# A change to a kernel

A Trainium2 kernel in raw Bass. Each change is traced through the code before it is run; then its result is given, and at the end why.

## The inputs

From the reference program:

~~~python
kernel_name = 'mk_conv_preact_d2_conv_nhwc384_r4_37ca4e'
~~~

The reference program's inputs, by name, type and shape:

~~~text
x: float32 [32, 56, 56, 96]
L0_conv_qkv_w: float32 [288, 96]
L0_conv_qkv_b: float32 [288]
L0_conv_proj_w: float32 [96, 96]
L0_conv_proj_b: float32 [96]
L0_conv_rel_table: float32 [169, 12]
~~~

## The kernel

This version passes the check below. Parts that the changes do not touch are left out, as marked.

~~~python
from contextlib import ExitStack
import numpy as np
import concourse.bass as bass
from concourse import mybir
F32 = mybir.dt.float32
BF16 = mybir.dt.bfloat16
ALU = mybir.AluOpType
ACT = mybir.ActivationFunctionType
AX = mybir.AxisListType
IMAGES, SIDE, C = 32, 56, 96
WIN, SHIFT, HEADS = 7, 3, 12
L = WIN * WIN
D = C // HEADS
UNITS = SIDE // WIN
PAIRS = SIDE // WIN // 2
STEPS = UNITS * PAIRS
TOK = UNITS * L
HQ = 4
HG = HEADS // HQ
HP = HEADS // 2
HALF = HEADS // 2 * L
SC = HEADS * L
VC = 2 * (D + 1)
GRP = 3
EPS = 1e-5
TINY = 1e-36
ROWS2 = 2 * SIDE
TILES = 4
PW = SIDE + 4
GROUPS = SIDE // (2 * TILES)
GTOK = TILES * ROWS2
ALL_UNITS = IMAGES * UNITS
ALL_STEPS = IMAGES * STEPS
ALL_GROUPS = IMAGES * GROUPS
LOADS = UNITS
LOAD_AT, FILL_AT, STATS_AT, HIGH_AT, LOW_AT = -78, -50, -49, -27, -27
QK_AT, V_AT, O_AT, TURN_O_AT, PROJ_AT, X1_AT, X1_STATS_AT = -15, 0, 6, 7, 8, 9, 11
STAGE_AT = -10
QK_AHEAD, X_AHEAD = (1 - QK_AT) // 4, (2 - FILL_AT) // 4
Y_AT, PAIR_AT, FOUR_AT, BOX_AT = 45, 46, 47, 48
SQ_AT, DEEP_AT, WIDE_AT, RATIO_AT, OUT_AT, STORE_AT = 49, 50, 51, 52, 53, 54
NORM1 = dict(aggr=-21, mean=-20, dev=-20, var=-19, root=-19, scale=-18, weights=-16, high=-16, fold=-15)
NORM2 = dict(aggr=39, mean=40, dev=40, var=41, root=41, scale=42)
FIRST_SLOT, END_SLOT = LOAD_AT, STEPS * (IMAGES - 1) + 4 * GROUPS + STORE_AT
K_ID, K_ROLL, K_BAND, K_GRP = 0, 128, 240, 336
K_MASK = 432
K_HALF = K_MASK + 4 * L
K_WIDE = K_HALF + 2
QN = 64 + L
K_PICK = K_WIDE + ROWS2
K_N = K_PICK + QN
def shape_constants():
    k = np.zeros((128, K_N), np.float32)
    k[:, K_ID:K_ID + 128] = np.eye(128)
    for j in range(2 * SIDE):
        k[j // SIDE * SIDE + (j % SIDE + SHIFT) % SIDE, K_ROLL + j] = 1
    for c in range(C):
        k[max(0, c - 10):min(C, c + 10), K_BAND + c] = 1
# ... lines 59 to 68 left out
    for last_row in range(2):
        for last_col in range(2):
            for w in range(2):
# ... lines 72 to 74 left out
                if last_col and w == 1:
                    cut |= region[1][:, None] != region[1][None, :]
                at = K_MASK + (2 * last_row + last_col) * L
                k[64 * w:64 * w + L, at:at + L] = np.where(cut, -100.0, 0.0)
    for h in range(2):
        k[64 * h:64 * h + L, K_HALF + h] = 1
    return k
def units(s, at):
    k = s - at
    return [k // 4] if k % 4 == 0 and 0 <= k // 4 < ALL_UNITS else []
def images(s, at):
    k = s - at
    return [k // STEPS] if k % STEPS == 0 and 0 <= k // STEPS < IMAGES else []
def group_of(k):
    m, v = divmod(k - DEEP_AT // 4, UNITS)
    return GROUPS * m + v if 0 <= m < IMAGES and v < GROUPS else None
def groups(s, at):
    k = s - at
    if k % 4:
        return []
    g = group_of(k // 4 + DEEP_AT // 4)
    return [] if g is None else [g]
def steps(j):
    return [j] if 0 <= j < ALL_STEPS else []
def build(nc, x, wT, bias_row, pT, pb_row, flipped, consts, out):
    ctx = ExitStack()
    with ctx:
        def sb(name, shape, dt=F32):
            return ctx.enter_context(nc.sbuf_tensor(name, shape, dt))
        def psum(name, shape):
            return ctx.enter_context(nc.psum_tensor(name, shape, F32))
        def signal(name):
            return ctx.enter_context(nc.semaphore(name))
        K = sb("K", [128, K_N])
        ident = K[:, K_ID:K_ID + 128]
        roll = K[:, K_ROLL:K_ROLL + 2 * SIDE]
        band = K[0:C, K_BAND:K_BAND + C]
        group = K[0:C, K_GRP:K_GRP + C]
        half_of = K[:, K_HALF:K_HALF + 2]
        pick = K[0:QN, K_PICK:K_PICK + QN]
        wide_count = K[0:ROWS2, K_WIDE:K_WIDE + ROWS2]
        WT = sb("WT", [C + 1, 3 * C])
        DG = sb("DG", [C + 1, C + 1])
        WH = sb("WH", [C + 1, 2 * C], BF16)
        WL = sb("WL", [C + 1, 2 * C], BF16)
        WHV = [sb(f"WHV{i}", [C + 1, C], BF16) for i in range(2)]
        WLV = [sb(f"WLV{i}", [C + 1, C], BF16) for i in range(2)]
        PT = sb("PT", [C + 1, C])
        table = [sb(f"table{i}", [128, SC]) for i in range(4)]
        tok_in = [sb(f"tok_in{i}", [2 * SIDE, 4, C]) for i in range(LOADS)]
        X = [sb(f"X{i}", [C, UNITS * TOK]) for i in range(2)]
        XH = sb("XH", [C + 1, UNITS * TOK + 16], BF16)
        XL = sb("XL", [C + 1, UNITS * TOK + 16], BF16)
        qn = [[sb(f"qn{p}{i}", [C, 2 * TOK], BF16) for i in range(2)] for p in "hl"]
        kn = [[sb(f"kn{p}{i}", [C, 2 * TOK], BF16) for i in range(2)] for p in "hl"]
        QS = [sb(f"QS{i}", [128, HG, 2 * TOK + 16], BF16) for i in range(2)]
        KS = sb("KS", [128, HG, 2 * TOK], BF16)
        KE = [sb(f"KE{i}", [128, HEADS, 2 * TOK], BF16) for i in range(2)]
        V = [sb(f"V{i}", [128, UNITS, HP, 2, D + 1]) for i in range(2)]
        T = [sb(f"T{i}", [128, HEADS, 64]) for i in range(4)]
        MX = [sb(f"MX{i}", [128, HEADS]) for i in range(4)]
        P32 = [sb(f"P32{i}", [128, HEADS, L]) for i in range(3)]
        bias_raw = P32[0][:, :, :].rearrange("p h k -> p (h k)").rearrange("p (k h) -> p k h", h=HEADS)
        rden = sb("rden", [128, PAIRS * HEADS])
        O = [sb(f"O{i}", [128, PAIRS, C]) for i in range(2)]
        OT = sb("OT", [C + 1, TOK])
        X1 = [sb(f"X1{i}", [C, SIDE * SIDE + 8]) for i in range(2)]
        Y = sb("Y", [C, 2 * TILES, PW])
# ... lines 143 to 146 left out
        SQ = sb("SQ", [C, GTOK])
# ... lines 148 to 160 left out
        pO = psum("pO", [128, 512])
        bankA, bankB, bankC = (psum(f"pM{i}", [128, 512]) for i in range(3))
        consts_in = signal("consts_in")
        bias_in = signal("bias_in")
        pool_fills = signal("pool_fills")
        dve_fills = signal("dve_fills")
        ones_ended = signal("ones_ended")
# ... lines 168 to 177 left out
        q_made = signal("q_made")
        k_made = signal("k_made")
# ... lines 180 to 197 left out
        x1_made = signal("x1_made")
        x1_stats = signal("x1_stats")
# ... lines 200 to 203 left out
        PE_LINKS, ACT_LINKS = (3, 2), (14, 11)
        folded = signal("folded")
# ... lines 206 to 220 left out
        def win_order(ap):
            return ap.rearrange("c (w i j) -> c i w j", w=UNITS, i=WIN)
        def image_rows(first, h2, tiles):
            rows = [(first + h2 + 2 * t + SHIFT) % SIDE for t in range(tiles)]
            cut = [t for t in range(1, tiles) if rows[t] < rows[t - 1]]
            edges = [0] + cut + [tiles]
            return [(a, b - a, rows[a]) for a, b in zip(edges[:-1], edges[1:])]
        def unit_runs(u):
            return [(h2, run) for h2 in range(2) for run in image_rows(WIN * u, h2, 4 - h2)]
        def store_runs(v):
            return [(h2, run) for h2 in range(2) for run in image_rows(2 * TILES * v, h2, TILES)]
        def loads_before(U):
            return 16 * sum(len(unit_runs(u % UNITS)) for u in range(U % LOADS, U + 1, LOADS))
        def stores_before(G):
            return 16 + 16 * sum(len(store_runs(k % GROUPS)) for k in range(G % 2, G, 2))
# ... lines 236 to 238 left out
        def _(sp):
            def load(U):
                m, u = divmod(U, UNITS)
                if U >= LOADS:
                    sp.wait_ge(xT_made, U - LOADS + 1)
                for h2, (t, n, row) in unit_runs(u):
                    src = x[m][row:row + 2 * n - 1:2, :, :].rearrange("t w c -> w t c")
                    sp.dma_start(tok_in[U % LOADS][SIDE * h2:SIDE * h2 + SIDE, t:t + n, :], src
                                 ).then_inc(loaded[U % LOADS], 16)
            def stage(S):
                b = S % 2
                sp.wait_ge(kl_made, 2 * S + 2)
                if S:
                    sp.wait_ge(staged, 16 * (3 * HG + HQ) * S)
                for r, part in enumerate((0, 0, 1)):
                    for gq in range(HG):
                        sp.dma_start(KS[r:128:4, gq, :], kn[part][b][32 * gq:32 * gq + 32, :]
                                     ).then_inc(k_stacked, 16)
                sp.wait_ge(ql_made, 2 * S + 2)
                if S >= 2:
                    sp.wait_ge(scores_made, 2 * PAIRS * (S - 1))
                for r, part in enumerate((0, 1, 0)):
                    for gq in range(HG):
                        sp.dma_start(QS[b][r:128:4, gq, 0:2 * TOK], qn[part][b][32 * gq:32 * gq + 32, :]
                                     ).then_inc(staged, 16)
                sp.wait_ge(k_stacked, 16 * 3 * HG * (S + 1))
                for i in range(HQ):
                    rows = slice(32 * i, 32 * i + 32)
                    sp.dma_start(KE[b][rows, i::HQ, :], KS[rows, :, :]).then_inc(staged, 16)
            def store(G):
                m, v = divmod(G, GROUPS)
                sp.wait_ge(out_made, G + 1)
                for h2, (t, n, row) in store_runs(v):
                    dst = out[m][row:row + 2 * n - 1:2, :, :].rearrange("t w c -> w t c")
                    sp.dma_start(dst, tok_out[G % 2][SIDE * h2:SIDE * h2 + SIDE, t:t + n, :]
                                 ).then_inc(stored[G % 2], 16)
            sp.dma_start(K[:, :], consts).then_inc(consts_in, 16)
            for U in range(UNITS):
                load(U)
            sp.dma_start(WT[0:C, :], wT).then_inc(consts_in, 16)
            sp.dma_start(WT[C:C + 1, :], bias_row).then_inc(consts_in, 16)
            sp.dma_start(PT[0:C, :], pT).then_inc(consts_in, 16)
            sp.dma_start(PT[C:C + 1, :], pb_row).then_inc(consts_in, 16)
            for i in range(2):
                sp.dma_start(tok_out[i][0:1, 0, :], pb_row).then_inc(stored[i], 16)
            sp.wait_ge(pool_fills, 1)
            for q in range(L):
                i, j = q // WIN, q % WIN
                src = flipped[WIN - 1 - i:2 * WIN - 1 - i, WIN - 1 - j:2 * WIN - 1 - j, :]
                sp.dma_start(bias_raw[q:q + 65:64, :, :].rearrange("p (i j) h -> p i (j h)", i=WIN),
                             src.rearrange("(o i) j h -> o i (j h)", o=1).broadcast_to([2, WIN, WIN * HEADS])
                             ).then_inc(bias_in, 16)
            sp.wait_ge(dve_fills, len(scores_operands))
            for s in range(FIRST_SLOT, END_SLOT + 1):
                for U in units(s, LOAD_AT):
                    if U >= UNITS:
                        load(U)
                for U in units(s, STAGE_AT - 4):
                    if U % 2:
                        stage(U // 2)
                for G in groups(s, STORE_AT):
                    store(G)
            for i in range(2):
                sp.wait_ge(stored[i], stores_before(ALL_GROUPS + (ALL_GROUPS - i) % 2))
        @block.tensor
        def _(pe):
            def turn_x(U):
                pe.wait_ge(loaded[U % LOADS], loads_before(U))
                k = U - X_AHEAD
                if k >= 0:
                    pe.wait_ge(v_kept, 2 * (k + 1))
                elif U:
                    pe.wait_ge(x_kept, U)
                for t in range(4):
                    n = 2 * SIDE if t < 3 else SIDE
                    mm = pe.transpose(bankA[0:C, 2 * SIDE * t:2 * SIDE * t + n], tok_in[U % LOADS][0:n, t, :],
                                      roll[0:n, 0:n])
                mm.then_inc(xT_made, 1)
            def project(dst, col, u, done):
                xs = slice(TOK * u, TOK * u + TOK)
                pe.matmul(dst[0:C, 0:TOK], WH[:, col:col + C], XH[:, xs], start=True, stop=False)
                pe.matmul(dst[0:C, 0:TOK], WH[:, col:col + C], XL[:, xs], start=False, stop=False)
                pe.matmul(dst[0:C, 0:TOK], WL[:, col:col + C], XH[:, xs], start=False, stop=True
                          ).then_inc(done, 1)
            def qk(U):
                m, u = divmod(U, UNITS)
                if u == 0:
                    pe.wait_ge(folded, 2 * m + 1)
                pe.wait_ge(xl_made, U + 1)
                if U >= QK_AHEAD + 2:
                    pe.wait_ge(x1_made, U - QK_AHEAD - 1)
                elif U:
                    pe.wait_ge(ql_made, U)
                project(bankB, 0, u, q_made)
                G = group_of(U - QK_AHEAD - 1)
                if G is not None:
                    pe.wait_ge(out_made, G + 1)
                elif U:
                    pe.wait_ge(kl_made, U)
                project(bankC, C, u, k_made)
            def values(U):
                m, u = divmod(U, UNITS)
                if u == 0:
                    pe.wait_ge(folded, 2 * m + 2)
                pe.wait_ge(xl_made, min(U + 2, ALL_UNITS) if u < UNITS - 1 else U + 1)
                if U >= 2:
                    pe.wait_ge(o_kept, U - 1)
                else:
                    pe.wait_ge(x_kept, U + X_AHEAD)
                for w in range(2):
                    for p in range(PAIRS):
                        at = TOK * u + L * (2 * p + w)
                        xh, xl = XH[:, at:at + 64], XL[:, at:at + 64]
                        col = (2 * p + w) * C // 2
                        for part, (lhs, rhs) in enumerate(((xh, WHV), (xh, WLV), (xl, WHV))):
                            for h in range(2):
                                wv = rhs[m % 2][:, :].rearrange("c (a h d) -> c a h d", h=2, d=D)
                                mm = pe.matmul(bankA[64 * h:64 * h + 64, col:col + C // 2], lhs, wv[:, :, h, :],
                                               start=(part == 0), stop=(part == 2))
                mm.then_inc(v_made, 1)
            def scores(j):
                U, p = divmod(j, PAIRS)
                u = U % UNITS
                if j % (2 * PAIRS) == 0:
                    pe.wait_ge(staged, 16 * (3 * HG + HQ) * (U // 2 + 1))
                if j:
                    pe.wait_ge(biased, j)
                Q, E = QS[u // 2 % 2], KE[u // 2 % 2]
                for w in range(2):
                    at = TOK * (u % 2) + L * (2 * p + w)
                    for gq, h0, h1 in ((0, 0, 4), (1, 4, 6), (1, 6, 8), (2, 8, 12)):
                        bank, col = divmod(h0 * L, HALF)
                        mm = pe.matmul(pS[64 * w:64 * w + 64, bank, col:col + (h1 - h0) * L],
                                       Q[:, gq, at:at + 64], E[:, h0:h1, at:at + L], start=True, stop=True)
                mm.then_inc(scores_made, 1)
            def turn_scores(j):
                pe.wait_ge(shifted, j + 1)
                if j:
                    pe.wait_ge(p_made, j)
                for h in range(HP):
                    c, at = divmod(h, HP // 2)
                    mm = pe.transpose(pP[:, c, QN * at:QN * at + QN], T[j % 4][0:QN, 2 * h:2 * h + 2, :], pick)
                mm.then_inc(turned, 1)
            def times_v(j):
                U, p = divmod(j, PAIRS)
# ... lines 384 to 388 left out
                for h in range(HP):
                    col = VC * (HP * p + h)
                    for w in range(2):
                        mm = pe.matmul(pO[64 * w:64 * w + L, col:col + VC], P32[j % 3][:, 2 * h + w, :],
                                       V[U % 2][:, 2 * p + w, h, :, :], start=True, stop=True)
                mm.then_inc(pv_made, 1)
            def turn_o(U):
                pe.wait_ge(o_made, U + 1)
                if U + 1 + X_AHEAD < ALL_UNITS:
                    pe.wait_ge(x_kept, U + 2 + X_AHEAD)
                elif U + 1 < ALL_UNITS:
                    pe.wait_ge(v_kept, 2 * (U + 2))
                else:
                    pe.wait_ge(o_kept, U)
                for p in range(PAIRS):
                    mm = pe.transpose(bankA[0:C, QN * p:QN * p + QN], O[U % 2][0:QN, p, :], pick)
                mm.then_inc(oT_made, 1)
            def project_o(U):
                pe.wait_ge(o_kept, U + 1)
                G = group_of(U + 1)
                if G is not None:
                    pe.wait_ge(ratio_made, G + 1)
                elif U + 1 + QK_AHEAD < ALL_UNITS:
                    pe.wait_ge(ql_made, U + 2 + QK_AHEAD)
                pe.matmul(bankB[0:C, 0:TOK], PT[:, :], OT[:, :], start=True, stop=True).then_inc(proj_made, 1)
            def norm_mean(m, which):
                pe.wait_ge(norm_aggr[which], m + 1)
                wait_for_values(m, which, "mean")
                pe.matmul(bankA[0:C, 0:1], group, mv[which][:, 0:1], start=True, stop=True
                          ).then_inc(norm_pe[which], 1)
            def norm_variance(m, which):
                pe.wait_ge(norm_act[which], ACT_LINKS[which] * m + 3)
                pe.matmul(bankA[0:C, 0:1], group, g[which][:, V2:V2 + 1], start=True, stop=True
                          ).then_inc(norm_pe[which], 1)
            def norm_weights(m):
                pe.wait_ge(norm_act[0], ACT_LINKS[0] * m + 12)
                wait_for_values(m, 0, "weights")
                pe.matmul(bankA[0:C + 1, 0:3 * C], DG[:, :], WT[:, :], start=True, stop=True
                          ).then_inc(norm_pe[0], 1)
            def wait_for_values(m, which, link):
                for U in units(STEPS * m + (NORM1, NORM2)[which][link], V_AT):
                    pe.wait_ge(v_kept, 2 * U + 2)
            def wait_for_statistics(s):
                for m in images(s - 1, NORM1["var"]):
                    pe.wait_ge(norm_act[0], ACT_LINKS[0] * m + 5)
                for m in images(s - 1, NORM2["var"]):
                    pe.wait_ge(norm_act[1], ACT_LINKS[1] * m + 5)
                for m in images(s - 2, NORM1["weights"]):
                    pe.wait_ge(folded, 2 * m + 2)
            def deep_squares(G):
                k = STEPS * (G // GROUPS) // 4 + G % GROUPS + DEEP_AT // 4
# ... lines 440 to 446 left out
                for t in range(TILES):
                    mm = pe.matmul(bankB[0:ROWS2, C * t:C * t + C], SQ[:, ROWS2 * t:ROWS2 * t + ROWS2], band,
                                   start=True, stop=True)
                mm.then_inc(csq_made, 1)
            def wide_squares(G):
                pe.wait_ge(csq_kept, G + 1)
                pe.matmul(bankB[0:ROWS2, 0:TILES * C], wide_count, csq[:, :], start=True, stop=True
                          ).then_inc(den_made, 1)
            def deep_y(G):
                k = STEPS * (G // GROUPS) // 4 + G % GROUPS + DEEP_AT // 4
                pe.wait_ge(ybox2_made, G + 1)
                if k + QK_AHEAD < ALL_UNITS:
                    pe.wait_ge(kl_made, k + QK_AHEAD + 1)
                else:
                    pe.wait_ge(out_made, G)
                for t in range(TILES):
                    mm = pe.matmul(bankC[0:ROWS2, C * t:C * t + C], ybox2[:, ROWS2 * t:ROWS2 * t + ROWS2], band,
                                   start=True, stop=True)
                mm.then_inc(num_made, 1)
            def turn_x1(G):
                m, v = divmod(G, GROUPS)
                pe.wait_ge(numt_made, G + 1)
                for t in range(TILES):
                    at = ROWS2 * (TILES * v + t)
                    mm = pe.transpose(bankC[0:ROWS2, C * t:C * t + C], X1[m % 2][0:C, at:at + ROWS2],
                                      ident[0:C, 0:C])
                mm.then_inc(x1T_made, 1)
            pe.wait_ge(consts_in, 16 * 5)
            pe.wait_ge(dve_fills, len(scores_operands) + 1)
# ... lines 476 to 508 left out
        def _(act):
            act.preload_act_table_set("natural_log_exp_and_others")
            def keep_x(U):
                m, u = divmod(U, UNITS)
                act.wait_ge(xT_made, U + 1)
                if U >= 2 * UNITS:
                    act.wait_ge(x1_made, U - 2 * UNITS + 1)
                src = bankA[0:C, 0:TOK].rearrange("c (i w j) -> c i w j", i=WIN, w=UNITS)
                act.activation(win_order(X[m % 2][:, TOK * u:TOK * u + TOK]), src, ACT.Copy).then_inc(x_kept, 1)
            def high_qk(U):
                b, s = U // 2 % 2, slice(TOK * (U % 2), TOK * (U % 2) + TOK)
                act.wait_ge(q_made, U + 1)
                if U >= 4:
                    act.wait_ge(staged, 16 * (3 * HG + HQ) * (U // 2 - 1))
                act.activation(qn[0][b][:, s], bankB[0:C, 0:TOK], ACT.Copy).then_inc(qh_made, 1)
                act.wait_ge(k_made, U + 1)
                act.activation(kn[0][b][:, s], bankC[0:C, 0:TOK], ACT.Copy).then_inc(kh_made, 1)
            def keep_v(U):
                act.wait_ge(v_made, U + 1)
                if U >= 2:
                    act.wait_ge(pv_made, PAIRS * (U - 1))
                for h in range(2):
                    ps = slice(64 * h, 64 * h + L)
                    act.activation(V[U % 2][ps, :, :, h, 0:D],
                                   bankA[ps, 0:PAIRS * C].rearrange("p (w a d) -> p w a d", w=UNITS, d=D), ACT.Copy
                                   ).then_inc(v_kept, 1)
            def exponentials(j):
                act.wait_ge(turned, j + 1)
                if j >= 3:
                    act.wait_ge(pv_made, j - 2)
                src = pP[:, :, 0:3 * QN].rearrange("p c (a q) -> p c a q", q=QN)[:, :, :, 0:2 * L]
                act.activation(P32[j % 3][:, :, :].rearrange("p (c a w) q -> p c a (w q)", c=2, w=2), src, ACT.Exp
                               ).then_inc(p_made, 1)
            def keep_o(U):
                act.wait_ge(oT_made, U + 1)
                if U:
                    act.wait_ge(proj_made, U)
                src = bankA[0:C, 0:PAIRS * QN].rearrange("c (a q) -> c a q", q=QN)[:, :, 0:2 * L]
                act.activation(OT[0:C, :].rearrange("c (a q) -> c a q", q=2 * L), src, ACT.Copy
                               ).then_inc(o_kept, 1)
            def norm_link(m, which, k, ins):
                ins.then_inc(norm_act[which], 1)
                act.wait_ge(norm_act[which], ACT_LINKS[which] * m + k)
            def norm_deviation(m, which):
                gw = g[which]
                act.wait_ge(norm_pe[which], PE_LINKS[which] * m + 1)
                norm_link(m, which, 1, act.activation(gw[:, MINUS_MEAN:MINUS_MEAN + 1], bankA[0:C, 0:1], ACT.Copy,
                                                      scale=-1.0))
                norm_link(m, which, 2, act.activation(gw[:, DEV:DEV + 1], bankA[0:C, 0:1], ACT.Identity,
                                                      scale=-1.0, bias=mv[which][:, 0:1]))
                norm_link(m, which, 3, act.activation(gw[:, V2:V2 + 1], gw[:, DEV:DEV + 1], ACT.Identity,
                                                      scale=gw[:, DEV:DEV + 1], bias=mv[which][:, 1:2]))
            def norm_root(m, which):
                gw = g[which]
                act.wait_ge(norm_pe[which], PE_LINKS[which] * m + 2)
                norm_link(m, which, 4, act.activation(gw[:, VE:VE + 1], bankA[0:C, 0:1], ACT.Identity,
                                                      bias=epsilon[:, 0:1]))
                norm_link(m, which, 5, act.activation(gw[:, LN:LN + 1], bankA[0:C, 0:1], ACT.Ln,
                                                      bias=epsilon[:, 0:1]))
            def norm_scale(m, which):
                gw = g[which]
                def col(i):
                    return gw[:, i:i + 1]
                norm_link(m, which, 6, act.activation(col(R0), col(LN), ACT.Exp, scale=-0.5))
                norm_link(m, which, 7, act.activation(col(SQR), col(R0), ACT.Square))
                norm_link(m, which, 8, act.activation(col(SQV), col(SQR), ACT.Identity, scale=col(VE)))
                norm_link(m, which, 9, act.activation(col(NW), col(SQV), ACT.Identity, scale=-0.5,
                                                      bias=one_half[:, 0:1]))
                if which and m:
                    act.wait_ge(sq_made, GROUPS * m)
                norm_link(m, which, 10, act.activation(col(RS), col(R0), ACT.Identity, scale=col(NW)))
                if which:
                    norm_link(m, 1, 11, act.activation(col(NB), col(MINUS_MEAN), ACT.Identity, scale=col(RS)))
                else:
                    norm_link(m, 0, 11, act.activation(DG[0:C, C:C + 1], col(MINUS_MEAN), ACT.Identity,
                                                       scale=col(RS)))
                    norm_link(m, 0, 12, act.activation(DG[0:C, 0:C], ident[0:C, 0:C], ACT.Identity, scale=col(RS)))
            def high_weights(m):
                act.wait_ge(norm_pe[0], PE_LINKS[0] * m + 3)
                if m:
                    act.wait_ge(k_made, UNITS * m)
                norm_link(m, 0, 13, act.activation(WH[:, :], bankA[0:C + 1, 0:2 * C], ACT.Copy))
                if m >= 2:
                    act.wait_ge(v_made, UNITS * (m - 1))
                norm_link(m, 0, 14, act.activation(WHV[m % 2][:, :], bankA[0:C + 1, 2 * C:3 * C], ACT.Copy))
            def normalise(G):
                m, v = divmod(G, GROUPS)
                x1 = X1[m % 2][:, GTOK * v:GTOK * v + GTOK].rearrange("c (r w) -> c r w", w=SIDE)
                if v == 0:
                    act.wait_ge(wrapped, (UNITS + 1) * (m + 1))
                if G:
                    act.wait_ge(ybox_step, 3 * G)
                act.activation(Y[:, :, 2:2 + SIDE], x1, ACT.Identity,
                               bias=g[1][:, NB:NB + 1], scale=g[1][:, RS:RS + 1]).then_inc(y_made, 1)
            def square(G):
                m, v = divmod(G, GROUPS)
                if G:
                    act.wait_ge(csq_made, G)
                act.activation(SQ[:, :], X1[m % 2][:, GTOK * v:GTOK * v + GTOK], ACT.Square,
                               bias=g[1][:, NB:NB + 1], scale=g[1][:, RS:RS + 1]).then_inc(sq_made, 1)
            def square_box(G):
                act.wait_ge(ybox_step, 3 * G + 3)
                if G:
                    act.wait_ge(num_made, G)
                act.activation(ybox2[:, :], ybox[:, :], ACT.Square).then_inc(ybox2_made, 1)
            def keep_squares(G):
                act.wait_ge(csq_made, G + 1)
                if G:
                    act.wait_ge(den_made, G)
                act.activation(csq[:, :], bankB[0:ROWS2, 0:TILES * C], ACT.Copy).then_inc(csq_kept, 1)
            def invert(G):
                act.wait_ge(den_made, G + 1)
                if G:
                    act.wait_ge(numt_made, G)
                act.activation(rd[:, :], bankB[0:ROWS2, 0:TILES * C], ACT.Ln, bias=tiny[0:ROWS2, 0:1]
                               ).then_inc(ln_made, 1)
                act.wait_ge(ln_made, G + 1)
                act.activation(rd[:, :], rd[:, :], ACT.Exp, scale=-1.0).then_inc(rd_made, 1)
            act.wait_ge(ones_ended, 1)
            act.wait_ge(dve_setup, 3)
            for s in range(FIRST_SLOT, END_SLOT + 1):
                for U in units(s, V_AT):
                    keep_v(U)
                for G in groups(s, SQ_AT):
                    square(G)
                for G in groups(s, Y_AT):
                    normalise(G)
                for U in units(s, FILL_AT):
                    keep_x(U)
                for U in units(s, TURN_O_AT):
# ... lines 639 to 659 left out
        def _(dve):
            def add_bias(j):
                U, p = divmod(j, PAIRS)
                dve.wait_ge(scores_made, j + 1)
                if j >= 4:
                    dve.wait_ge(turned, j - 3)
                tab = table[2 * (U % UNITS == UNITS - 1) + (p == PAIRS - 1)]
                dve.tensor_tensor(T[j % 4][:, :, 0:L].rearrange("p (b h) k -> p b h k", b=2),
                                  pS[:, :, 0:HALF].rearrange("p b (h k) -> p b h k", k=L),
                                  tab[:, :].rearrange("p (b h k) -> p b h k", b=2, k=L), ALU.add
                                  ).then_inc(biased, 1)
            def maximum(j):
                dve.wait_ge(biased, j + 1)
                dve.tensor_reduce(MX[j % 4][:, :], T[j % 4][:, :, 0:L],
                                  AX.X, ALU.max).then_inc(maxed, 1)
            def low_q(U):
                b, s = U // 2 % 2, slice(TOK * (U % 2), TOK * (U % 2) + TOK)
                dve.wait_ge(qh_made, U + 1)
                dve.tensor_tensor(qn[1][b][:, s], bankB[0:C, 0:TOK], qn[0][b][:, s], ALU.subtract
                                  ).then_inc(ql_made, 1)
            def low_k(U):
                b, s = U // 2 % 2, slice(TOK * (U % 2), TOK * (U % 2) + TOK)
                dve.wait_ge(kh_made, U + 1)
                dve.tensor_tensor(kn[1][b][:, s], bankC[0:C, 0:TOK], kn[0][b][:, s], ALU.subtract
                                  ).then_inc(kl_made, 1)
            got = pO[:, 0:PAIRS * HP * VC].rearrange("p (a d) -> p a d", d=D + 1)
            def invert_sums(U):
                dve.wait_ge(pv_made, PAIRS * U + PAIRS)
                if U:
                    dve.wait_ge(o_made, U)
                dve.reciprocal(rden[:, :], got[:, :, D]).then_inc(rden_made, 1)
            def divide_o(U):
                dve.wait_ge(rden_made, U + 1)
                if U >= 2:
                    dve.wait_ge(oT_made, U - 1)
                dve.tensor_tensor(O[U % 2][:, :, :].rearrange("p a (h d) -> p (a h) d", d=D), got[:, :, 0:D],
                                  rden[:, :].unsqueeze(2).broadcast_to([128, PAIRS * HEADS, D]), ALU.mult
                                  ).then_inc(o_made, 1)
            def add_residual(U):
                m, u = divmod(U, UNITS)
                dve.wait_ge(proj_made, U + 1)
                if m >= 2:
                    dve.wait_ge(x1T_made, GROUPS * (m - 2) + min(u, GROUPS - 1) + 1)
                dst = X1[m % 2][0:C, TOK * u + SHIFT:TOK * u + SHIFT + TOK].rearrange("c (i w j) -> c i w j", i=WIN, j=WIN)
                src = bankB[0:C, 0:TOK].rearrange("c (w i j) -> c i w j", w=UNITS, i=WIN)
                dve.tensor_tensor(dst, src, win_order(X[m % 2][:, TOK * u:TOK * u + TOK]), ALU.add
                                  ).then_inc(x1_made, 1)
            def stats_of_x1(U):
                m, u = divmod(U, UNITS)
                dve.wait_ge(x1_made, U + 1)
                dve.bn_stats(stats[1][:, u, :], X1[m % 2][0:C, TOK * u + SHIFT:TOK * u + SHIFT + TOK]
                             ).then_inc(x1_stats, 1)
            def stats_of_x(U):
                m, u = divmod(U, UNITS)
                dve.wait_ge(x_kept, U + 1)
                dve.bn_stats(stats[0][:, u, :], X[m % 2][:, TOK * u:TOK * u + TOK]).then_inc(x_stats, 1)
            def norm_mean(m, which):
                dve.wait_ge((x_stats, x1_stats)[which], UNITS * (m + 1))
                if m:
                    dve.wait_ge(norm_act[which], ACT_LINKS[which] * m)
                dve.bn_aggr(mv[which][:, :], stats[which][:, :, :].rearrange("c u s -> c (u s)")
                            ).then_inc(norm_aggr[which], 1)
            def fold(m):
                dve.wait_ge(norm_act[0], ACT_LINKS[0] * m + 14)
                dve.tensor_tensor(WL[:, :], bankA[0:C + 1, 0:2 * C], WH[:, :], ALU.subtract).then_inc(folded, 1)
                dve.tensor_tensor(WLV[m % 2][:, :], bankA[0:C + 1, 2 * C:3 * C], WHV[m % 2][:, :], ALU.subtract
                                  ).then_inc(folded, 1)
            def scale_squares(G):
                dve.wait_ge(rd_made, G + 1)
                dve.scalar_tensor_tensor(out=bankB[0:ROWS2, 0:TILES * C], in0=bankB[0:ROWS2, 0:TILES * C], scalar=TINY,
                                         in1=rd[:, :], op0=ALU.add, op1=ALU.mult).then_inc(dent_made, 1)
            def scale_boxes(G):
                dve.wait_ge(num_made, G + 1)
                if G:
                    dve.wait_ge(out_made, G)
                dve.scalar_tensor_tensor(out=numt[:, :], in0=bankC[0:ROWS2, 0:TILES * C], scalar=TINY,
                                         in1=rd[:, :], op0=ALU.add, op1=ALU.mult).then_inc(numt_made, 1)
            def ratio(G):
                dve.wait_ge(dent_made, G + 1)
                dve.wait_ge(numt_made, G + 1)
                dve.scalar_tensor_tensor(out=numt[:, :], in0=bankB[0:ROWS2, 0:TILES * C], scalar=-2.0, in1=numt[:, :],
                                         op0=ALU.add, op1=ALU.mult).then_inc(ratio_made, 1)
            def result(G):
                dve.wait_ge(x1T_made, G + 1)
                dve.wait_ge(ratio_made, G + 1)
                dve.wait_ge(stored[G % 2], stores_before(G))
                dve.tensor_tensor(tok_out[G % 2][:, :, :].rearrange("p t c -> p (t c)"),
                                  bankC[0:ROWS2, 0:TILES * C], numt[:, :], ALU.subtract).then_inc(out_made, 1)
            def setup_link(k, ins):
                ins.then_inc(dve_setup, 1)
                dve.wait_ge(dve_setup, k)
            def make_tables():
                dve.wait_ge(bias_in, 16 * L)
                setup_link(8, dve.tensor_copy(table[0][:, :].rearrange("p (h k) -> p h k", h=HEADS),
                                              bias_raw[:, :, :].rearrange("p k h -> p h k")))
                for i, t in enumerate((3, 2, 1, 0)):
                    mask = K[:, K_MASK + L * t:K_MASK + L * t + L].unsqueeze(1).broadcast_to([128, HEADS, L])
                    setup_link(9 + i, dve.tensor_tensor(
                        table[t][:, :].rearrange("p (h k) -> p h k", h=HEADS),
                        table[0][:, :].rearrange("p (h k) -> p h k", h=HEADS), mask, ALU.add))
# ... lines 760 to 765 left out
            dve.memset(epsilon[:, :], EPS).then_inc(dve_setup, 1)
            dve.memset(one_half[:, :], 1.5).then_inc(dve_setup, 1)
            setup_link(4, dve.tensor_scalar(WT[:, 0:C], WT[:, 0:C], float(D) ** -0.5, None, ALU.mult))
            for b in range(2):
                setup_link(5 + b, dve.tensor_copy(
                    V[b][:, :, :, :, D].rearrange("p w a h -> p (w a) h"),
                    half_of.unsqueeze(1).broadcast_to([128, UNITS * HP, 2])))
            setup_link(7, dve.tensor_copy(DG[C:C + 1, :], K[C:C + 1, K_ID:K_ID + C + 1]))
            for s in range(FIRST_SLOT, END_SLOT + 1):
                if s == -2:
                    make_tables()
                for m in images(s, NORM1["fold"]):
                    fold(m)
                for j in steps(s + 1):
                    add_bias(j)
                for U in units(s, X1_AT):
                    add_residual(U)
                for U in units(s, QK_AT + 1):
                    low_k(U)
                for U in units(s, STATS_AT):
                    stats_of_x(U)
                for j in steps(s + 1):
                    maximum(j)
                for G in groups(s, RATIO_AT):
                    scale_squares(G)
                    scale_boxes(G)
                    ratio(G)
                for G in groups(s, OUT_AT):
                    result(G)
                for U in units(s, QK_AT):
                    low_q(U)
                for U in units(s, O_AT):
                    invert_sums(U)
                    divide_o(U)
                for U in units(s, X1_AT):
                    if U % UNITS == UNITS - 1:
                        stats_of_x1(U)
                for U in units(s, X1_STATS_AT):
                    if U % UNITS < UNITS - 1:
                        stats_of_x1(U)
                for m in images(s, NORM1["aggr"]):
                    norm_mean(m, 0)
                for m in images(s, NORM2["aggr"]):
                    norm_mean(m, 1)
        @block.gpsimd
        def _(pool):
            def high_x(U):
                m, u = divmod(U, UNITS)
                s = slice(TOK * u, TOK * u + TOK)
                pool.wait_ge(x_kept, U + 1)
                if m:
                    pool.wait_ge(v_made, U - UNITS + 1)
                pool.tensor_copy(XH[0:C, s], X[m % 2][:, s]).then_inc(xh_made, 1)
            def low_x(U):
                m, u = divmod(U, UNITS)
                s = slice(TOK * u, TOK * u + TOK)
                pool.wait_ge(xh_made, U + 1)
                pool.tensor_tensor(XL[0:C, s], X[m % 2][:, s], XH[0:C, s], ALU.subtract).then_inc(xl_made, 1)
            def pairs_of_y(G):
                pool.wait_ge(y_made, G + 1)
                pool.tensor_tensor(y2[:, :, 0:SIDE + 3], Y[:, :, 0:SIDE + 3], Y[:, :, 1:SIDE + 4], ALU.add
                                   ).then_inc(ybox_step, 1)
            def fours_of_y(G):
                pool.wait_ge(ybox_step, 3 * G + 1)
                pool.tensor_tensor(y4[:, :, :], y2[:, :, 0:SIDE], y2[:, :, 2:SIDE + 2], ALU.add
                                   ).then_inc(ybox_step, 1)
            def box(G):
                pool.wait_ge(ybox_step, 3 * G + 2)
                if G:
                    pool.wait_ge(ybox2_made, G)
                pool.tensor_tensor(ybox[:, :].rearrange("c (r w) -> c r w", w=SIDE), y4[:, :, :],
                                   Y[:, :, 4:SIDE + 4], ALU.add).then_inc(ybox_step, 1)
            def wrap(U):
# ... lines 839 to 842 left out
                if U:
                    pool.wait_ge(wrapped, (UNITS + 1) * m + u)
                n = WIN if u < UNITS - 1 else WIN - 1
                pool.tensor_copy(of_row[:, WIN * u:WIN * u + n, 0:SHIFT], after[:, WIN * u:WIN * u + n, 0:SHIFT]
                                 ).then_inc(wrapped, 1)
                if n < WIN:
                    end = SIDE * SIDE
                    pool.wait_ge(wrapped, (UNITS + 1) * m + UNITS)
                    pool.tensor_copy(X1[m % 2][0:C, end - SIDE:end - SIDE + SHIFT], X1[m % 2][0:C, end:end + SHIFT]
                                     ).then_inc(wrapped, 1)
            def shift(j):
                pool.wait_ge(maxed, j + 1)
                t = T[j % 4][:, :, 0:L]
                pool.tensor_tensor(t, t, MX[j % 4][:, :].unsqueeze(2).broadcast_to([128, HEADS, L]),
                                   ALU.subtract).then_inc(shifted, 1)
            zero = [P32[0], XL, V[0], V[1], T[0], T[1], T[2], T[3], O[0], O[1], Y]
            one = [XH, OT]
            for t in zero:
                pool.memset(t[tuple([slice(None)] * len(t.shape))], 0.0).then_inc(pool_fills, 1)
            for t in one:
                pool.memset(t[tuple([slice(None)] * len(t.shape))], 1.0).then_inc(pool_fills, 1)
            pool.wait_ge(pool_fills, len(zero) + len(one))
            pool.memset(XH[0:C, UNITS * TOK:], 0.0).then_inc(ones_ended, 1)
            for s in range(FIRST_SLOT, END_SLOT + 1):
                for G in groups(s, BOX_AT):
                    box(G)
                for j in steps(s + 1):
                    shift(j)
                for G in groups(s, PAIR_AT):
                    pairs_of_y(G)
                for G in groups(s, FOUR_AT):
                    fours_of_y(G)
                for U in units(s, HIGH_AT):
                    high_x(U)
                for U in units(s, LOW_AT):
                    low_x(U)
                for U in units(s, X1_STATS_AT + 1):
# ... lines 880 to 884 left out
def kernel(x, L0_conv_qkv_w, L0_conv_qkv_b, L0_conv_proj_w, L0_conv_proj_b, L0_conv_rel_table):
# ... lines 886 to 896 left out
    }
    nc = bacc.Bacc("TRN2", target_bir_lowering=False, num_devices=1)
    args = [nc.dram_tensor(k, a.shape, mybir.dt.from_np(a.dtype), kind="ExternalInput").ap()
            for k, a in arrays.items()]
    out = nc.dram_tensor("out", (IMAGES, SIDE, SIDE, C), F32, kind="ExternalOutput").ap()
# ... lines 902 to 905 left out
~~~

## The check

Each version is built for the chip and then run in the instruction-level simulator with its race detector on. The run must end, and the outputs must be finite and agree with the reference within bounds. A version can fail by a data race, a semaphore race, a deadlock, NaN or inf, wrong values, a read of memory that it has not written, or a refusal by the build. The simulator fills memory that was never written with NaN and refuses most reads of bytes that still belong to an earlier tile.

## Change 1, to the kernel above

~~~diff
--- before.py
+++ after.py
@@ -33,14 +33,14 @@
 ALL_STEPS = IMAGES * STEPS
 ALL_GROUPS = IMAGES * GROUPS
 LOADS = UNITS
-LOAD_AT, FILL_AT, STATS_AT, HIGH_AT, LOW_AT = -78, -50, -49, -27, -27
+LOAD_AT, FILL_AT, STATS_AT, HIGH_AT, LOW_AT = -82, -54, -53, -27, -27
 QK_AT, V_AT, O_AT, TURN_O_AT, PROJ_AT, X1_AT, X1_STATS_AT = -15, 0, 6, 7, 8, 9, 11
 STAGE_AT = -10
 QK_AHEAD, X_AHEAD = (1 - QK_AT) // 4, (2 - FILL_AT) // 4
-Y_AT, PAIR_AT, FOUR_AT, BOX_AT = 45, 46, 47, 48
-SQ_AT, DEEP_AT, WIDE_AT, RATIO_AT, OUT_AT, STORE_AT = 49, 50, 51, 52, 53, 54
-NORM1 = dict(aggr=-21, mean=-20, dev=-20, var=-19, root=-19, scale=-18, weights=-16, high=-16, fold=-15)
-NORM2 = dict(aggr=39, mean=40, dev=40, var=41, root=41, scale=42)
+Y_AT, PAIR_AT, FOUR_AT, BOX_AT = 53, 54, 55, 56
+SQ_AT, DEEP_AT, WIDE_AT, RATIO_AT, OUT_AT, STORE_AT = 57, 58, 59, 60, 61, 62
+NORM1 = dict(aggr=-25, mean=-24, dev=-24, var=-23, root=-23, scale=-22, weights=-20, high=-20, fold=-19)
+NORM2 = dict(aggr=39, mean=48, dev=48, var=49, root=49, scale=50)
 FIRST_SLOT, END_SLOT = LOAD_AT, STEPS * (IMAGES - 1) + 4 * GROUPS + STORE_AT
 K_ID, K_ROLL, K_BAND, K_GRP = 0, 128, 240, 336
 K_MASK = 432
@@ -115,8 +115,8 @@
         wide_count = K[0:ROWS2, K_WIDE:K_WIDE + ROWS2]
         WT = sb("WT", [C + 1, 3 * C])
         DG = sb("DG", [C + 1, C + 1])
-        WH = sb("WH", [C + 1, 2 * C], BF16)
-        WL = sb("WL", [C + 1, 2 * C], BF16)
+        WH = [sb(f"WH{i}", [C + 1, 2 * C], BF16) for i in range(2)]
+        WL = [sb(f"WL{i}", [C + 1, 2 * C], BF16) for i in range(2)]
         WHV = [sb(f"WHV{i}", [C + 1, C], BF16) for i in range(2)]
         WLV = [sb(f"WLV{i}", [C + 1, C], BF16) for i in range(2)]
         PT = sb("PT", [C + 1, C])
@@ -273,6 +273,7 @@
                     sp.dma_start(dst, tok_out[G % 2][SIDE * h2:SIDE * h2 + SIDE, t:t + n, :]
                                  ).then_inc(stored[G % 2], 16)
             sp.dma_start(K[:, :], consts).then_inc(consts_in, 16)
+            sp.wait_ge(pool_fills, LOADS)
             for U in range(UNITS):
                 load(U)
             sp.dma_start(WT[0:C, :], wT).then_inc(consts_in, 16)
@@ -281,7 +282,7 @@
             sp.dma_start(PT[C:C + 1, :], pb_row).then_inc(consts_in, 16)
             for i in range(2):
                 sp.dma_start(tok_out[i][0:1, 0, :], pb_row).then_inc(stored[i], 16)
-            sp.wait_ge(pool_fills, 1)
+            sp.wait_ge(pool_fills, LOADS + 1)
             for q in range(L):
                 i, j = q // WIN, q % WIN
                 src = flipped[WIN - 1 - i:2 * WIN - 1 - i, WIN - 1 - j:2 * WIN - 1 - j, :]
@@ -310,15 +311,14 @@
                 elif U:
                     pe.wait_ge(x_kept, U)
                 for t in range(4):
-                    n = 2 * SIDE if t < 3 else SIDE
-                    mm = pe.transpose(bankA[0:C, 2 * SIDE * t:2 * SIDE * t + n], tok_in[U % LOADS][0:n, t, :],
-                                      roll[0:n, 0:n])
+                    at = 2 * SIDE * t
+                    mm = pe.transpose(bankA[0:C, at:at + 2 * SIDE], tok_in[U % LOADS][:, t, :], roll[0:2 * SIDE, :])
                 mm.then_inc(xT_made, 1)
-            def project(dst, col, u, done):
+            def project(dst, col, m, u, done):
                 xs = slice(TOK * u, TOK * u + TOK)
-                pe.matmul(dst[0:C, 0:TOK], WH[:, col:col + C], XH[:, xs], start=True, stop=False)
-                pe.matmul(dst[0:C, 0:TOK], WH[:, col:col + C], XL[:, xs], start=False, stop=False)
-                pe.matmul(dst[0:C, 0:TOK], WL[:, col:col + C], XH[:, xs], start=False, stop=True
+                pe.matmul(dst[0:C, 0:TOK], WH[m % 2][:, col:col + C], XH[:, xs], start=True, stop=False)
+                pe.matmul(dst[0:C, 0:TOK], WH[m % 2][:, col:col + C], XL[:, xs], start=False, stop=False)
+                pe.matmul(dst[0:C, 0:TOK], WL[m % 2][:, col:col + C], XH[:, xs], start=False, stop=True
                           ).then_inc(done, 1)
             def qk(U):
                 m, u = divmod(U, UNITS)
@@ -329,13 +329,13 @@
                     pe.wait_ge(x1_made, U - QK_AHEAD - 1)
                 elif U:
                     pe.wait_ge(ql_made, U)
-                project(bankB, 0, u, q_made)
+                project(bankB, 0, m, u, q_made)
                 G = group_of(U - QK_AHEAD - 1)
                 if G is not None:
                     pe.wait_ge(out_made, G + 1)
                 elif U:
                     pe.wait_ge(kl_made, U)
-                project(bankC, C, u, k_made)
+                project(bankC, C, m, u, k_made)
             def values(U):
                 m, u = divmod(U, UNITS)
                 if u == 0:
@@ -348,12 +348,12 @@
                 for w in range(2):
                     for p in range(PAIRS):
                         at = TOK * u + L * (2 * p + w)
-                        xh, xl = XH[:, at:at + 64], XL[:, at:at + 64]
+                        xh, xl = XH[:, at:at + L], XL[:, at:at + L]
                         col = (2 * p + w) * C // 2
                         for part, (lhs, rhs) in enumerate(((xh, WHV), (xh, WLV), (xl, WHV))):
                             for h in range(2):
                                 wv = rhs[m % 2][:, :].rearrange("c (a h d) -> c a h d", h=2, d=D)
-                                mm = pe.matmul(bankA[64 * h:64 * h + 64, col:col + C // 2], lhs, wv[:, :, h, :],
+                                mm = pe.matmul(bankA[64 * h:64 * h + L, col:col + C // 2], lhs, wv[:, :, h, :],
                                                start=(part == 0), stop=(part == 2))
                 mm.then_inc(v_made, 1)
             def scores(j):
@@ -585,9 +585,9 @@
                     norm_link(m, 0, 12, act.activation(DG[0:C, 0:C], ident[0:C, 0:C], ACT.Identity, scale=col(RS)))
             def high_weights(m):
                 act.wait_ge(norm_pe[0], PE_LINKS[0] * m + 3)
-                if m:
-                    act.wait_ge(k_made, UNITS * m)
-                norm_link(m, 0, 13, act.activation(WH[:, :], bankA[0:C + 1, 0:2 * C], ACT.Copy))
+                if m >= 2:
+                    act.wait_ge(k_made, UNITS * (m - 1))
+                norm_link(m, 0, 13, act.activation(WH[m % 2][:, :], bankA[0:C + 1, 0:2 * C], ACT.Copy))
                 if m >= 2:
                     act.wait_ge(v_made, UNITS * (m - 1))
                 norm_link(m, 0, 14, act.activation(WHV[m % 2][:, :], bankA[0:C + 1, 2 * C:3 * C], ACT.Copy))
@@ -721,7 +721,7 @@
                             ).then_inc(norm_aggr[which], 1)
             def fold(m):
                 dve.wait_ge(norm_act[0], ACT_LINKS[0] * m + 14)
-                dve.tensor_tensor(WL[:, :], bankA[0:C + 1, 0:2 * C], WH[:, :], ALU.subtract).then_inc(folded, 1)
+                dve.tensor_tensor(WL[m % 2][:, :], bankA[0:C + 1, 0:2 * C], WH[m % 2][:, :], ALU.subtract).then_inc(folded, 1)
                 dve.tensor_tensor(WLV[m % 2][:, :], bankA[0:C + 1, 2 * C:3 * C], WHV[m % 2][:, :], ALU.subtract
                                   ).then_inc(folded, 1)
             def scale_squares(G):
@@ -778,20 +778,20 @@
                     fold(m)
                 for j in steps(s + 1):
                     add_bias(j)
+                for G in groups(s, RATIO_AT):
+                    scale_squares(G)
+                    scale_boxes(G)
+                    ratio(G)
                 for U in units(s, X1_AT):
                     add_residual(U)
+                for G in groups(s, OUT_AT):
+                    result(G)
                 for U in units(s, QK_AT + 1):
                     low_k(U)
                 for U in units(s, STATS_AT):
                     stats_of_x(U)
                 for j in steps(s + 1):
                     maximum(j)
-                for G in groups(s, RATIO_AT):
-                    scale_squares(G)
-                    scale_boxes(G)
-                    ratio(G)
-                for G in groups(s, OUT_AT):
-                    result(G)
                 for U in units(s, QK_AT):
                     low_q(U)
                 for U in units(s, O_AT):
@@ -855,7 +855,7 @@
                 t = T[j % 4][:, :, 0:L]
                 pool.tensor_tensor(t, t, MX[j % 4][:, :].unsqueeze(2).broadcast_to([128, HEADS, L]),
                                    ALU.subtract).then_inc(shifted, 1)
-            zero = [P32[0], XL, V[0], V[1], T[0], T[1], T[2], T[3], O[0], O[1], Y]
+            zero = [*tok_in, P32[0], XL, V[0], V[1], T[0], T[1], T[2], T[3], O[0], O[1], Y]
             one = [XH, OT]
             for t in zero:
                 pool.memset(t[tuple([slice(None)] * len(t.shape))], 0.0).then_inc(pool_fills, 1)
~~~

### Trace

1. The hunks in order.
 - Slots: load, fill and stats move by -4, NORM1 by -4, Y to STORE by +8, NORM2 mean to scale by +8; NORM2 aggr stays at 39.
 - `WH`, `WL` become two buffers each, indexed `m % 2`.
 - SP: two waits on `pool_fills`, at 8 and 9.
 - `turn_x`: tile 3 is 112 wide.
 - `project` and `qk` take `m`.
 - `values`: 49 stationary columns and 49 output partitions.
 - `high_weights` and `fold`: new indices and wait.
 - DVE loop: ratio and result move ahead of `maximum`.
 - Pool: `tok_in` joins `zero`, at its front.

2. Fills. Can a load overtake its memset? `zero = [*tok_in, P32[0], ...]` puts the eight `tok_in` at counts 1 to 8, and SP holds at `sp.wait_ge(pool_fills, LOADS)`. P32[0] is the ninth fill, and the bias DMAs wait for `LOADS + 1`. All increments come from Pool in sequence. Pool waits on nothing before them, so SP cannot hang there. Any `pool_fills` wait in DVE lines 760 to 765 is left out; it is not judged.

3. `turn_x`. For t=3, `unit_runs` gives h2=1 only three tiles, so rows 56..111 of tile 3 are never loaded; the memset supplies zeros there. Input is 112 partitions by 96, `roll[0:112, :]` is 112 by 112, and output columns 336..447 lie within the 512 of bankA. `keep_x` reads 0..391. Columns 392..447 are zeros that no printed reader takes. A NaN in those rows is excluded by the zeros.

4. `values`. `XH[:, at:at + L]` gives 49 output partitions at 0 or 64. `keep_v` reads `slice(64 * h, 64 * h + L)`, exactly those. The PSUM page of the Trainium skill says a first matmul clears bits over the bank and the quadrants it writes; parts 1 and 2 of one column block directly follow that block's own part 0 in the same quadrants, and finished blocks keep their data. The sums hold.

5. Weights. `high_weights(m)` at 32m-20 and `fold(m)` at 32m-19 now meet `qk` of unit 7 of image m-1, at 32m-32+28-15 = 32m-19. That reader uses the other buffer. The buffer being written was last read by image m-2: `act.wait_ge(k_made, UNITS * (m - 1))` covers it (m=2: k_made 8, units 0..7). WL is written after norm_act 14m+14, which is after that wait. `qk` at u=0 waits folded 2m+1, and folded increments in DVE order. WHV and WLV are held by v_made 8(m-1), as printed. The growth is 768 bytes per partition; the sum cannot be formed with `csq`, `rd` and others unprinted.

6. Input lead. X_AHEAD = 56//4 = 14. `turn_x(U)` falls near 4U-54 = 4(U-14)+2 and waits v_kept 2(U-13), whose `keep_v` is at 4U-56. `turn_o(U-15)` at 4U-53 waits x_kept U+1, satisfied by `keep_x(U)`. `values(1)` waits x_kept 15, and unit 14 is kept at slot 2. Last trips: `turn_o(241)` has 256 < 256 false, so it waits v_kept 486, from unit 242 at slot 968, before 971. `keep_x(16)` waits x1_made 1: `add_residual(0)` is at slot 9, keep_x at 10. The margin is one slot but in the right direction. `load(U)` at 4U-82 needs the transpose of U-8 at 4U-86.

7. Norms in bankA. NORM1 mean, var and weights are at -24, -23 and -20, the same phases mod 4 as `values` and `turn_x`. NORM2 mean for m is 32m+48 = 32(m+2)-16, past the NORM1 fold at -19, so the two chains do not interleave. Could a writer hit bankA while statistics are being read? `wait_for_statistics` holds slots var+1 and weights+2, which are -22 and -18, before the transposes there. NORM2's var is at 49, held at 50. Aggregation stays at 39: `mv[1]` of m is written at 32m+39, and the previous reader finished at 32m+18, enforced by norm_act 11m. Scale(m) waits sq_made 7m; the last square of m-1 is at 32m+49, scale is at 32m+50.

8. Groups. DEEP_AT//4 = 14, so k = 14+8m+v with a gap every eighth k. Phases are unchanged (58 mod 4 = 50 mod 4). `qk(U)` waits the result of group_of(U-5): result slot 4(U-5)+5 = 4U-15, the same slot, and DVE issues `result` before `low_q`. `deep_y` at k=251 (group v=5 of image 29) waits kl_made 256; k=252 and later wait out_made, which follows. X1 reuse: transpose of group v of m-2 is near 32m+4v-3, `add_residual` at 32m+4v+9, and x1T_made enforces it.

9. Tail of bankB. `project_o(U)` skips both waits when group_of(U+1) is None and U+5 >= 256. The gap k = 253 gives U = 252: no ratio wait, and 257 < 256 is false. Previously the gap at 251 still had the ql_made wait. Is the read of bankB by `add_residual(251)` at slot 1013 ordered before this write? The remaining wait is o_kept 253: keep_o(252) needs oT_made 253, which needs o_made 253, which is `divide_o(252)` on DVE at slot 1014. That sits after `add_residual(251)` in DVE program order, with `dve.wait_ge(rden_made, 253)` before it. The PSUM page says the VectorE queue is strict FIFO. Thus the write follows the read through DVE order, without a direct semaphore. The deep_squares wait for the next group, k=254, is in left-out lines 440 to 446.

10. DVE reorder. `scale_squares`, `scale_boxes` and `ratio` now precede `maximum(s+1)`; so does `result`. Could the producer on PE or ACT wait for that same maximum? `ratio` needs rd_made and num_made; `result` needs x1T_made, whose printed waits are numt_made alone. A cycle would need PE or ACT to handle turned step s+1 ahead of them in that slot. The PE and ACT loop bodies are left out at 476 to 508 and 639 to 659, so this stays unproved. At slot 61, `add_residual` precedes `result`; `ratio` at 60 precedes `add_residual` at 61, agreeing with `project_o` waiting on ratio_made.

11. Forecast. No printed line yields a certain fault. The riskiest new access is the bankB write of `project_o(252)`, closed by the o_made chain through DVE order; next is the moved `result`, whose partner loop is unseen. A pass is the likelier result, with a race at the tail or a deadlock from the reorder as the remaining risks.

Verdict before the run: it passes the check (chance of passing: 73 in 100).

### Result

The version passed the check. It also gave the right result on a Trainium2 chip.

## Why change 1 passed

A near version failed with a data race:

~~~text
RaceCondition: Single-core race (core 0)
READ(stats1) without proper synchronization with prior op WRITE(stats1) which is DVE instruction #208, but this READ is only synchronized with DVE instructions through #205.
Prior Instruction I-72854 : DVE BNStats wait:S[x1_made]>=9 out=[dt.float32@stats1_set:[[48, 96], [1, 6]]] in=[dt.float32@X11_set+3:[[3144, 96], [1, 392]]]  update:S[x1_stats]++1
Current Instruction I-72856 : DVE BNStatsAggregate wait:S[x1_stats]>=8 out=[dt.float32@mv1_set:[[2, 96], [1, 2]]] in=[dt.float32@stats1_set:[[48, 96], [1, 48]]]  update:S[norm2_aggr]++1
~~~

From that version to this one:

~~~diff
--- before.py
+++ after.py
@@ -38,8 +38,8 @@
 STAGE_AT = -10
 QK_AHEAD, X_AHEAD = (1 - QK_AT) // 4, (2 - FILL_AT) // 4
-Y_AT, PAIR_AT, FOUR_AT, BOX_AT = 49, 50, 51, 52
-SQ_AT, DEEP_AT, WIDE_AT, RATIO_AT, OUT_AT, STORE_AT = 53, 54, 55, 56, 57, 58
+Y_AT, PAIR_AT, FOUR_AT, BOX_AT = 53, 54, 55, 56
+SQ_AT, DEEP_AT, WIDE_AT, RATIO_AT, OUT_AT, STORE_AT = 57, 58, 59, 60, 61, 62
 NORM1 = dict(aggr=-25, mean=-24, dev=-24, var=-23, root=-23, scale=-22, weights=-20, high=-20, fold=-19)
-NORM2 = dict(aggr=43, mean=44, dev=44, var=45, root=45, scale=46)
+NORM2 = dict(aggr=39, mean=48, dev=48, var=49, root=49, scale=50)
 FIRST_SLOT, END_SLOT = LOAD_AT, STEPS * (IMAGES - 1) + 4 * GROUPS + STORE_AT
 K_ID, K_ROLL, K_BAND, K_GRP = 0, 128, 240, 336
~~~

The place that could most easily break is `stats[1]`, which has one buffer for all images. `stats_of_x1(U)` runs at slot 4U+11 (`X1_STATS_AT`), or at 4U+9 for the last unit of an image. Image m's last statistics, unit 8m+7, are therefore written at 32m+37, and image m+1's unit 0 overwrites `stats[1][:, 0, :]` at 32m+43.

The line `NORM2 = dict(aggr=39, mean=48, ...)` keeps the aggregation at 32m+39, between the two, although the rest of the chain moved by 8.

The near version had `aggr=43`. In slot 43 the DVE loop issues `stats_of_x1` under `X1_STATS_AT` before `norm_mean(m, 1)`. The message shows this pair for m=0: I-72854 waits `x1_made` >= 9, so it is unit 8, image 1's first. I-72856 then reads all 48 columns, waiting only for `x1_stats` >= 8. The ninth write is not covered, and image 0 would take image 1's unit 0.

The deciding rule, that a same-engine read after a write on the Vector engine needs a wait or an explicit drain, agrees with the message and with the Vector engine page. With 39 the wait for 8 covers every write issued before the read. `mv[1]` may then hold its values until 48, because the next aggregation is at 71.

The trace in hindsight. One remark in step 7 does not hold by the printed constants, without harm to the verdict; Step 7 came nearest to the real cause: "Aggregation stays at 39" is right, but it tested only `mv[1]` and did not ask when `stats[1]` is overwritten at 32m+43, the hazard the near version met. Its numbers recount: 32m+49 and 32m+50, and 32m+18 as the end of the previous chain, which the wait on `norm_act` covers; the last printed reader of `mv[1]`, `norm_deviation`, is already at 32m+16.

Its remark on "same phases mod 4" is the one that does not hold: -24, -23 and -20 are 0, 1 and 0 mod 4, while `V_AT` is 0 and `FILL_AT` is 2, and the held slots -22 and -18 are the ones that share the phase of `FILL_AT`. The slots in which PE issues `values` and `turn_x` are in the left-out PE loop. Step 10 left its deadlock question open on left-out PE and ACT loops; the pass settles it, as it does step 9's bankB order through `o_made`. Step 2's DVE lines 760 to 765 were also unseen.

To carry over. When slots of a software pipeline are shifted, check for each single-buffered statistics tile that the aggregation is still issued before the next image's first write, including the order of blocks within one slot.
